# A change to a kernel

A Trainium2 kernel in Tile for eight cores. Each change is traced through the code before it is run; then its result is given, and at the end why.

## The inputs

From the reference program:

~~~python
kernel_name = 'mk_flamingo_gated_d1_seqx_r4_573a83'
~~~

The reference program's inputs, by name, type and shape, before any split over the cores:

~~~text
x: bfloat16 [16, 128, 256]
ctx_1024: bfloat16 [16, 128, 256]
g_xattn: bfloat16 [1]
g_ffn: bfloat16 [1]
L0_xattn_Wq: bfloat16 [256, 256]
L0_xattn_bq: bfloat16 [256]
L0_xattn_Wk: bfloat16 [256, 256]
L0_xattn_bk: bfloat16 [256]
L0_xattn_Wv: bfloat16 [256, 256]
L0_xattn_bv: bfloat16 [256]
L0_xattn_Wo: bfloat16 [256, 256]
L0_xattn_bo: bfloat16 [256]
L0_ffn_Wg: bfloat16 [256, 16]
L0_ffn_W1: bfloat16 [16, 256, 512]
L0_ffn_b1: bfloat16 [16, 512]
L0_ffn_W11: bfloat16 [16, 256, 512]
L0_ffn_b11: bfloat16 [16, 512]
L0_ffn_W2: bfloat16 [16, 512, 256]
L0_ffn_b2: bfloat16 [16, 256]
L0_ffn_Ws1: bfloat16 [256, 1024]
L0_ffn_bs1: bfloat16 [1024]
L0_ffn_Ws11: bfloat16 [256, 1024]
L0_ffn_bs11: bfloat16 [1024]
L0_ffn_Ws2: bfloat16 [1024, 256]
L0_ffn_bs2: bfloat16 [256]
~~~

## The kernel

This version passes the check below.

~~~python
import numpy as np
import concourse.bass as bass
import concourse.tile as tile
from concourse import mybir
from concourse.libnrt import (
    TRN2_NUM_CORES_PER_NODE as NODE,
    PhysicalAddress,
    get_dma_mask_from_physical,
    logical_to_physical_core_id,
)
from concourse.kernels.custom_comms.operand import DstId, remote_transfer
F32 = mybir.dt.float32
BF = mybir.dt.bfloat16
U16 = mybir.dt.uint16
U32 = mybir.dt.uint32
I32 = mybir.dt.int32
ALU = mybir.AluOpType
ACT = mybir.ActivationFunctionType
AX = mybir.AxisListType
C = 56
CAP = 56
NE = 16
G4 = 4
def input_shard_spec():
    a = ("core_a", "core_b", "hbm")
    return {"x": (a, None, None), "ctx_1024": (a, None, None)}
def _bf16_bits(a):
    return (np.ascontiguousarray(a, dtype=np.float32).view(np.uint32) >> 16).astype(np.uint16)
def kernel(tc, ins, outs):
    nc = tc.nc
    with tc.sbuf_pool(name="w", bufs=1) as wp, tc.sbuf_pool(name="s", bufs=1) as sp, \
            tc.psum_pool(name="ps", bufs=1) as pp:
        rx = [sp.tile([128, G4, 2, 2, C], BF, name=f"rx{i}") for i in range(2)]
        yr = [sp.tile([2 * C, 4, 256], BF, name=f"yr{i}") for i in range(2)]
        every = [sp.tile([128, 8, 256], BF, name=f"every{i}") for i in range(2)]
        with tc.collective(replica_groups=[list(range(8))], shared_outs=[t[:] for t in rx + yr + every], sems=8) as cc:
            with tc.manual_schedule():
                _body(tc, nc, ins, outs, wp, sp, pp, cc, rx, yr, every)
def _body(tc, nc, ins, outs, wp, sp, pp, cc, rx, yr, every):
    V, A, P, T, SP = nc.vector, nc.scalar, nc.gpsimd, nc.tensor, nc.sync
    out = outs[0]
    p = np.arange(128)
    cb_np = np.concatenate([(p[:, None] < p[None, :]), np.ones((128, 128)),
                            np.broadcast_to(np.arange(1, 129), (128, 128)), p[:, None]], 1)
    cf_np = np.concatenate([(p[:, None] // 16 % 4 == np.arange(8)[None, :]), np.broadcast_to(np.arange(16), (128, 16)),
                            np.broadcast_to(np.arange(1, 129), (128, 128))], 1).astype(np.float32)
    NB = cb_np.shape[1]
    cb_d = nc.inline_tensor(_bf16_bits(cb_np), name="cb16")
    cf_d = nc.inline_tensor(np.ascontiguousarray(cf_np), name="cf32")
    def st(shape, dt, name, bufs=None):
        if bufs:
            return sp.tile(shape, dt, name=name, tag=name, bufs=bufs)
        return sp.tile(shape, dt, name=name)
    def gen(dt=F32, tag="g", bufs=6):
        return pp.tile([128, 512] if dt == F32 else [128, 1024], dt, name=tag, tag=tag, bufs=bufs)
    def on_arms(f):
        for arm in tc.SwitchCoreId([mybir.EngineType.Pool], n=2 * NODE):
            phys_of = [logical_to_physical_core_id(lg, arm.node_id_4 & 1, trn_type="TRN2") for lg in range(NODE)]
            base = arm.logical % NODE
            base -= base % 8
            f(arm.logical % 8, phys_of[base:base + 8])
    def pick(ps, pd, n, taken):
        free = get_dma_mask_from_physical(ps, pd) & ~taken
        mine = [e for e in range(16) if free >> e & 1][:n]
        assert len(mine) == n
        return sum(1 << e for e in mine)
    def xfer(pd, mask, sem, src, dst):
        pa = PhysicalAddress.from_phys(pd)
        return remote_transfer(dst_ids=[DstId(rid=pa.rid, pnc=pa.pnc)], dma_engine_mask=mask, remote_sem=sem.sem, src=src, dst=dst)
    x = st([128, 2, 256], BF, "x")
    cx = st([128, 2, 256], BF, "cx")
    wraw = [st([128, 2, 256], BF, f"wraw{i}") for i in range(4)]
    cbu = st([128, NB], U16, "cb")
    idt = st([128, 128], BF, "idt")
    cf = st([128, 152], F32, "cf")
    cb, idb = cbu[:].bitcast(BF), idt[:]
    browa = st([128, 128], BF, "browa")
    browb = st([128, 128], BF, "browb")
    vpad = st([128, 256], BF, "vpad")
    gx = st([128, 2], BF, "gx")
    wg = st([128, 2, 16], BF, "wg")
    b2p = st([128, 256], BF, "b2p")
    b1p = st([128, 2, 512], BF, "b1p")
    qM = st([128, 2, 2, 256], BF, "qM")
    ws1 = wp.tile([128, 2, 1024], BF, name="ws1")
    ws11 = wp.tile([128, 2, 1024], BF, name="ws11")
    ws2 = wp.tile([128, 8, 256], BF, name="ws2")
    w1 = wp.tile([128, 4, 2, 512], BF, name="w1")
    w11 = wp.tile([128, 4, 2, 512], BF, name="w11")
    w2 = wp.tile([128, 4, 4, 256], BF, name="w2")
    wz = st([128, 128], BF, "wz")
    nhalf = st([128, 2], F32, "nhalf")
    G = st([128, 2, 128], BF, "G")
    msk = st([128, 2, 128], BF, "msk")
    va = st([128, 2, 16, 17], BF, "va")
    def wload(eng, i, n):
        eng.dma_start(out=wraw[i][:], in_=ins["L0_xattn_" + n][:, :].rearrange("(k p) d -> p k d", p=128))
    def rows(eng, dst, name):
        eng.dma_start(out=dst, in_=ins["L0_" + name][:].rearrange("(t p) -> t p", p=128))
    dmy = st([128, 1], F32, "dmy")
    V.memset(idt[:], 0.0)
    V.memset(wz[:], 0.0)
    P.affine_select(out=idb, in_=idb, compare_op=ALU.not_equal, fill=1.0, base=0, pattern=[[-1, 128]], channel_multiplier=1)
    V.memset(nhalf[:], -0.5)
    A.activation(dmy[:], nhalf[:, 0:1], ACT.Exp)
    V.memset(browa[:], 0.0)
    SP.dma_start(out=x[:], in_=ins["x"][:, :, :].rearrange("b t d -> t b d"))
    A.dma_start(out=cx[:], in_=ins["ctx_1024"][:, :, :].rearrange("b t d -> t b d"))
    wload(SP, 0, "Wk")
    wload(SP, 1, "Wq")
    rows(P, browa[2:4, :], "xattn_bk")
    rows(P, browa[0:2, :], "xattn_bq")
    SP.dma_start(out=cf[:, 0:24], in_=cf_d[:, 0:24])
    wload(SP, 2, "Wv")
    for t_ in (browb, vpad, b2p, G, msk):
        V.memset(t_[:], 0.0)
    V.memset(G[:, :, 16:17], 1.0)
    V.memset(va[:, :, :, 16:17], 1.0)
    V.memset(qM[:], 0.0)
    wload(SP, 3, "Wo")
    SP.dma_start(out=cbu[:], in_=cb_d[:, :])
    SP.dma_start(out=cf[:, 24:152], in_=cf_d[:, 24:152])
    SP.dma_start(out=gx[:, 0:1], in_=ins["g_xattn"][:].unsqueeze(0).to_broadcast([128, 1]))
    SP.dma_start(out=gx[:, 1:2], in_=ins["g_ffn"][:].unsqueeze(0).to_broadcast([128, 1]))
    SP.dma_start(out=wg[:], in_=ins["L0_ffn_Wg"][:, :].rearrange("(k p) e -> p k e", p=128))
    rows(SP, browb[0:8, :], "ffn_bs1")
    rows(SP, browb[8:16, :], "ffn_bs11")
    rows(SP, browb[48:50, :], "xattn_bv")
    rows(SP, browb[50:52, :], "xattn_bo")
    SP.dma_start(out=vpad[0:1, :], in_=ins["L0_xattn_bo"][:].unsqueeze(0))
    pid = SP.partition_id()
    e0 = (pid % G4) * 4
    for i, n in enumerate(["b1", "b11"]):
        SP.dma_start(out=browb[16 + 16 * i:32 + 16 * i, :], in_=ins["L0_ffn_" + n][bass.ds(e0, 4), :].rearrange("e (t p) -> (e t) p", p=128))
    SP.dma_start(out=ws1[:], in_=ins["L0_ffn_Ws1"][:, :].rearrange("(k p) h -> p k h", p=128))
    SP.dma_start(out=ws11[:], in_=ins["L0_ffn_Ws11"][:, :].rearrange("(k p) h -> p k h", p=128))
    SP.dma_start(out=ws2[:], in_=ins["L0_ffn_Ws2"][:, :].rearrange("(t p) d -> p t d", p=128))
    SP.dma_start(out=w1[:], in_=ins["L0_ffn_W1"][bass.ds(e0, 4)].rearrange("e (k p) h -> p e k h", p=128))
    SP.dma_start(out=w11[:], in_=ins["L0_ffn_W11"][bass.ds(e0, 4)].rearrange("e (k p) h -> p e k h", p=128))
    SP.dma_start(out=w2[:], in_=ins["L0_ffn_W2"][bass.ds(e0, 4)].rearrange("e (t p) d -> p e t d", p=128))
    SP.dma_start(out=b2p[0:16, :], in_=ins["L0_ffn_b2"][:, :])
    SP.dma_start(out=b2p[16:17, :], in_=ins["L0_ffn_bs2"][:].unsqueeze(0))
    tri_, ones_, iotac, ecol = (cb[:, 0:128], cb[:, 128:256], cb[:, 256:384], cb[:, 384:385])
    hmf, iota16, iotaf = cf[:, 0:8], cf[:, 8:24], cf[:, 24:152]
    wps = gen()
    def warm(n):
        for _ in range(n):
            T.matmul(wps[:].rearrange("p (r t) -> p r t", r=4), lhsT=wz[:], rhs=wz[:].unsqueeze(1).to_broadcast([128, 4, 128]), start=True, stop=True)
    warm(6)
    xn = st([128, 2, 256], BF, "xn")
    mva, rsa = st([128, 2, 2], F32, "mva"), st([128, 2], F32, "rsa")
    s6s = [st([128, 6], F32, f"s6{b}") for b in range(2)]
    for b in range(2):
        V.bn_stats(s6s[b][:], x[:, b, :])
    for b in range(2):
        V.bn_aggr(mva[:, b], s6s[b][:])
    V.tensor_scalar(rsa[:], mva[:, :, 1], 1e-5, None, op0=ALU.add)
    P.tensor_tensor(rsa[:], rsa[:], nhalf[:], op=ALU.pow)
    P.memset(b1p[:], 0.0)
    SP.dma_start(out=b1p[0:16, 0, :], in_=ins["L0_ffn_b1"][:, :])
    SP.dma_start(out=b1p[0:16, 1, :], in_=ins["L0_ffn_b11"][:, :])
    def tr4(src, dst, evac):
        t = gen(BF)
        for k in range(2):
            for o in range(2):
                T.transpose(t[:, k * 256 + o * 128:k * 256 + o * 128 + 128], src[:, o, k * 128:k * 128 + 128], idb)
        evac(dst[:], t[:, 0:512].rearrange("p (k t) -> p k t", k=2))
    wT = [st([128, 2, 256], BF, f"wT{i}") for i in range(4)]
    cT = st([128, 2, 256], BF, "cT")
    xT = st([128, 2, 256], BF, "xT")
    kT = st([128, 2, 256], BF, "kT")
    kM = st([128, 2, 4, 256], BF, "kM")
    bca = st([128, 4], F32, "bca")
    bvc = st([128, 2], BF, "bvc")
    def proj(wi, rhs, o):
        t = gen()
        for k in range(2):
            T.matmul(t[:, 0:256], lhsT=wT[wi][:, k, o * 128:o * 128 + 128], rhs=rhs[:, k, :], start=k == 0, stop=k == 1)
        return t
    tr4(wraw[0], wT[0], V.tensor_copy)
    tr4(cx, cT, A.copy)
    tr4(wraw[1], wT[1], A.copy)
    t = gen(BF)
    T.transpose(t[:, 0:128], browa[:], idb)
    for b in range(2):
        V.tensor_scalar(xn[:, b, :], x[:, b, :], mva[:, b, 0:1], rsa[:, b:b + 1], op0=ALU.subtract, op1=ALU.mult)
    V.tensor_copy(bca[:], t[:, 0:4])
    tk = [proj(0, cT, 0)]
    tr4(xn, xT, V.tensor_copy)
    tk.append(proj(0, cT, 1))
    warm(1)
    tq = [proj(1, xT, o) for o in range(2)]
    def k_out(o):
        A.activation(kT[:, o, :], tk[o][:, 0:256], ACT.Identity, bias=bca[:, 2 + o:3 + o])
    def q_out(o, f):
        h = slice(64 * f, 64 * f + 64)
        A.activation(qM[h, o, f, :], tq[o][h, 0:256], ACT.Identity, bias=bca[h, o:o + 1])
    k_out(0)
    q_out(0, 0)
    q_out(0, 1)
    k_out(1)
    def kmask(o, lo, hi):
        for h in range(4):
            V.tensor_scalar(kM[:, o, h, lo:hi], kT[:, o, lo:hi], hmf[:, h:h + 1], None, op0=ALU.mult)
    kmask(0, 0, 128)
    kmask(0, 128, 256)
    def vproj():
        tr4(wraw[2], wT[2], A.copy)
    def vproj2():
        t = gen()
        for b in range(2):
            for k in range(2):
                T.matmul(t[:, b * 256:b * 256 + 256], lhsT=cT[:, k, b * 128:b * 128 + 128], rhs=wT[2][:, k, :], start=k == 0, stop=k == 1)
        A.copy(va[:, :, :, 0:16], t[:].rearrange("p (b h d) -> p b h d", b=2, h=16))
    x1 = st([128, 2, 256], F32, "x1")
    tg = st([128, 2], F32, "tg")
    nms, pTs, aos = {}, {}, {}
    def s_max(i):
        b, g = divmod(i, 4)
        s_ps = gen()
        T.matmul(s_ps[:].rearrange("p (h t) -> p h t", h=4), lhsT=qM[:, g // 2, g % 2, b * 128:b * 128 + 128],
                 rhs=kM[:, g // 2, :, b * 128:b * 128 + 128], start=True, stop=True)
        nm = st([128, 4], BF, "nm", 4)
        V.tensor_reduce(nm[:], s_ps[:].rearrange("p (h t) -> p h t", h=4), axis=AX.X, op=ALU.max, negate=True)
        nms[i] = nm
    def s_exp(i):
        b, g = divmod(i, 4)
        stp = gen()
        for h in range(4):
            T.matmul(stp[:, h * 128:h * 128 + 128], lhsT=kM[:, g // 2, h, b * 128:b * 128 + 128],
                     rhs=qM[:, g // 2, g % 2, b * 128:b * 128 + 128], start=h == 0, stop=False, skip_group_check=True)
        for h in range(4):
            T.matmul(stp[:, h * 128:h * 128 + 128], lhsT=nms[i][:, h:h + 1].to_broadcast([128, 128]), rhs=idb, start=False, stop=h == 3, skip_group_check=True)
        pT = st([128, 4, 128], BF, "pT", 4)
        A.activation(pT[:], stp[:].rearrange("p (h t) -> p h t", h=4), ACT.Exp, scale=0.25)
        pTs[i] = pT
    def av(i):
        b, g = divmod(i, 4)
        if g == 0:
            aos[b] = gen(tag="ao", bufs=2)
        for h in range(4):
            hh = 4 * g + h
            T.matmul(aos[b][:, hh * 17:hh * 17 + 17], lhsT=pTs[i][:, h, :], rhs=va[:, b, hh, :], start=True, stop=True)
    ats, atT, ops = {}, {}, {}
    def norm(b):
        rec = st([128, 16], F32, "rec", 2)
        aov = aos[b][:, 0:272].rearrange("p (h d) -> p h d", d=17)
        V.reciprocal(rec[:], aov[:, :, 16])
        at = st([128, 16, 16], BF, "at", 2)
        V.tensor_tensor(at[:], aov[:, :, 0:16], rec[:].unsqueeze(2).to_broadcast([128, 16, 16]), op=ALU.mult)
        ats[b] = at
    xpb, obias = st([128, 2, 256], F32, "xpb"), st([128, 256], F32, "obias")
    def x_bias():
        t = gen()
        T.matmul(t[:, 0:256], lhsT=ones_, rhs=vpad[:], start=True, stop=False)
        for k in range(2):
            T.matmul(t[:, 0:256], lhsT=bvc[:, k:k + 1].to_broadcast([128, 128]), rhs=wT[3][:, k, :], start=False, stop=k == 1)
        A.activation(obias[:], t[:, 0:256], ACT.Identity, scale=tg[:, 0:1])
        P.tensor_tensor(xpb[:], x[:], obias[:].unsqueeze(1).to_broadcast([128, 2, 256]), op=ALU.add)
    def norm_t(b):
        t = gen(BF)
        for k in range(2):
            T.transpose(t[:, k * 128:k * 128 + 128], ats[b][:, 8 * k:8 * k + 8, :].rearrange("p h d -> p (h d)"), idb)
        aT = st([128, 2, 128], BF, "aT", 2)
        A.copy(aT[:], t[:, 0:256].rearrange("p (k t) -> p k t", k=2))
        atT[b] = aT
    def wo(b):
        ops[b] = gen()
        for k in range(2):
            T.matmul(ops[b][:, 0:256], lhsT=atT[b][:, k, :], rhs=wT[3][:, k, :], start=k == 0, stop=k == 1)
    def x1_nat(b):
        V.scalar_tensor_tensor(x1[:, b, :], ops[b][:, 0:256], tg[:, 0:1], xpb[:, b, :], op0=ALU.mult, op1=ALU.add)
    xTr = st([128, 2, 2, 128], F32, "xTr")
    tgb = st([128, 2], F32, "tgb")
    def x_raw_t():
        t = gen()
        for m in range(2):
            for k in range(2):
                T.matmul(t[:, m:m + 1], lhsT=wT[3][:, k, m * 128:m * 128 + 128], rhs=bvc[:, k:k + 1], start=k == 0, stop=k == 1)
        V.tensor_tensor(tgb[:], t[:, 0:2], bcb[:, 50:52], op=ALU.add)
        V.tensor_scalar(tgb[:], tgb[:], tg[:, 0:1], None, op0=ALU.mult)
        t = gen(BF)
        for m in range(2):
            for b in range(2):
                T.transpose(t[:, m * 256 + b * 128:m * 256 + b * 128 + 128], x[:, b, m * 128:m * 128 + 128], idb)
        return t
    def x_raw_t2(t):
        for m in range(2):
            A.activation(xTr[:, :, m, :], t[:, m * 256:m * 256 + 256].rearrange("p (b t) -> p b t", b=2), ACT.Identity, bias=tgb[:, m:m + 1])
    opT = {}
    def woT(b):
        t = gen()
        for m in range(2):
            for k in range(2):
                T.matmul(t[:, m * 128:m * 128 + 128], lhsT=wT[3][:, k, m * 128:m * 128 + 128], rhs=atT[b][:, k, :], start=k == 0, stop=k == 1)
        opT[b] = t
    def x1_tr(b):
        V.scalar_tensor_tensor(xfT[:, b], opT[b][:, 0:256].rearrange("p (m t) -> p m t", m=2), tg[:, 0:1], xTr[:, b], op0=ALU.mult, op1=ALU.add)
    xb = st([128, 2, 256], BF, "xb")
    xfT = st([128, 2, 2, 128], F32, "xfT")
    xbT = st([128, 2, 2, 128], BF, "xbT")
    oo = st([128, 2, 2, 16], BF, "oo")
    pos1 = st([128, 2, 16], BF, "pos1")
    wgf = st([128, 2, 16], F32, "wgf")
    S = st([128, 2, 16, C], BF, "S")
    Sg = st([128, 2, 16, C], BF, "Sg")
    mvb, rsb = st([128, 2, 2], F32, "mvb"), st([128, 2], F32, "rsb")
    lgs = {}
    m8t = st([128, 2, 8], F32, "m8t")
    def center_wg():
        t = gen()
        for k in range(2):
            T.matmul(t[:, 0:16], lhsT=ones_, rhs=wg[:, k, :], start=k == 0, stop=k == 1)
        V.scalar_tensor_tensor(wgf[:], t[:, 0:16].unsqueeze(1).to_broadcast([128, 2, 16]), -1 / 256, wg[:], op0=ALU.mult, op1=ALU.add)
    s6b = {}
    def ln2_s(b):
        s6b[b] = st([128, 6], F32, "s6b", 2)
        V.bn_stats(s6b[b][:], x1[:, b, :])
    def ln2_g(b):
        V.bn_aggr(mvb[:, b], s6b[b][:])
    def ln2_a(b):
        V.tensor_scalar(rsb[:, b:b + 1], mvb[:, b, 1:2], 1e-5, None, op0=ALU.add)
        P.tensor_tensor(rsb[:, b:b + 1], rsb[:, b:b + 1], nhalf[:, 0:1], op=ALU.pow)
    def ln2_b(b):
        V.tensor_scalar(xb[:, b, :], x1[:, b, :], mvb[:, b, 0:1], rsb[:, b:b + 1], op0=ALU.subtract, op1=ALU.mult)
    def xb_t(b):
        t = gen(BF)
        for k in range(2):
            T.transpose(t[:, k * 128:k * 128 + 128], xb[:, b, k * 128:k * 128 + 128], idb)
        A.copy(xbT[:, b], t[:, 0:256].rearrange("p (k t) -> p k t", k=2))
    def logits(b):
        lg = gen()
        for k in range(2):
            T.matmul(lg[:, 0:16], lhsT=xfT[:, b, k, :], rhs=wgf[:, k, :], start=k == 0, stop=k == 1)
        lgs[b] = lg
    i8s = {}
    def topk(b):
        V.max(m8t[:, b], lgs[b][:, 0:16])
    def topk2(b):
        i8s[b] = st([128, 8], U32, "i8", 2)
        V.max_index(i8s[b][:], m8t[:, b], lgs[b][:, 0:16])
    def topk3(b):
        V.tensor_tensor(oo[:, b], i8s[b][:, 0:2].unsqueeze(2).to_broadcast([128, 2, 16]), iota16.unsqueeze(1).to_broadcast([128, 2, 16]), op=ALU.is_equal)
    def topk4(b):
        V.tensor_tensor(msk[:, b, 0:16], oo[:, b, 0], oo[:, b, 1], op=ALU.add)
    pps = {}
    def position(b):
        t = gen()
        for k in range(2 * b):
            T.matmul(t[:, 0:16], lhsT=ones_, rhs=oo[:, 0, k], start=k == 0, stop=False)
        for k in range(2):
            T.matmul(t[:, 0:16], lhsT=tri_, rhs=oo[:, b, k], start=b == 0 and k == 0, stop=k == 1)
        pps[b] = t
    def position2(b):
        V.scalar_tensor_tensor(pos1[:, b, :], pps[b][:, 0:16], 1.0, msk[:, b, 0:16], op0=ALU.add, op1=ALU.mult)
    def build_S(b, c):
        V.tensor_tensor(S[:, b].rearrange("p (d l) s -> p d l s", d=4)[:, :, 2 * c:2 * c + 2],
                        pos1[:, b, :].rearrange("p (d l) -> p d l", d=4)[:, :, 2 * c:2 * c + 2].unsqueeze(3).to_broadcast([128, 4, 2, C]),
                        iotac[:, 0:C].unsqueeze(1).unsqueeze(1).to_broadcast([128, 4, 2, C]), op=ALU.is_equal)
    gk = st([128, 2, 2], F32, "gk")
    gd, gth = st([128, 2], F32, "gd"), st([128, 2], F32, "gth")
    go, ga = st([128, 2, 16], F32, "go"), st([128, 2, 16], F32, "ga")
    def gates_a():
        V.tensor_tensor(gd[:], m8t[:, :, 0], m8t[:, :, 1], op=ALU.subtract)
    def gates_c():
        V.tensor_scalar(gk[:, :, 0], gth[:], 0.5, 0.5, op0=ALU.mult, op1=ALU.add)
        V.tensor_scalar(gk[:, :, 1], gth[:], -0.5, 0.5, op0=ALU.mult, op1=ALU.add)
        P.tensor_tensor(go[:], oo[:, :, 1], gk[:, :, 1:2].to_broadcast([128, 2, 16]), op=ALU.mult)
        P.tensor_tensor(ga[:], oo[:, :, 0], gk[:, :, 0:1].to_broadcast([128, 2, 16]), op=ALU.mult)
        P.tensor_tensor(G[:, :, 0:16], go[:], ga[:], op=ALU.add)
    def build_Sg(b):
        P.tensor_tensor(Sg[:, b], S[:, b], G[:, b, 0:16].unsqueeze(2).to_broadcast([128, 16, C]), op=ALU.mult)
    bcb = st([128, 52], F32, "bcb")
    hs = st([128, 2, 8, 128], BF, "hs")
    def ffn1(dst, W1, W11, rhs, n, b1, b11, eng=None):
        t = gen()
        for k in range(2):
            T.matmul(t[:, 0:n], lhsT=W1(k), rhs=rhs(k), start=k == 0, stop=k == 1)
        for k in range(2):
            T.matmul(t[:, n:2 * n], lhsT=W11(k), rhs=rhs(k), start=k == 0, stop=k == 1)
        s = st([128, 256], BF, "sil", 4)
        A.activation(s[:, 0:n], t[:, 0:n], ACT.Silu, bias=b1)
        if eng is P:
            u = st([128, 128], BF, "gat", 4)
            A.activation(u[:], t[:, n:2 * n], ACT.Identity, bias=b11)
            P.tensor_tensor(dst, u[:], s[:, 0:n], op=ALU.mult)
        else:
            V.scalar_tensor_tensor(dst, t[:, n:2 * n], b11, s[:, 0:n], op0=ALU.add, op1=ALU.mult)
    def shared1(b, h, eng=None):
        ffn1(hs[:, b, h, :], lambda k: ws1[:, k, h * 128:h * 128 + 128], lambda k: ws11[:, k, h * 128:h * 128 + 128],
             lambda k: xbT[:, b, k, :], 128, bcb[:, h:h + 1], bcb[:, 8 + h:9 + h], eng)
    acc = []
    nb, bse = st([128, 4], F32, "nb"), st([128, 2], F32, "bse")
    nbb = st([128, 1], BF, "nbb")
    ux, tot = st([128, 16], F32, "ux"), st([128, 1], I32, "tot")
    def shared2(b, lo=0, hi=8):
        for h in range(lo, hi):
            T.matmul(acc[b][:, 0:256], lhsT=hs[:, b, h, :], rhs=ws2[:, h, :], start=h == 0, stop=False)
    gT = [st([128, 4, 2, 2, C], BF, f"gT{c}") for c in range(2)]
    gps = {}
    def gather(b, c):
        for m in range(2):
            if b == 0:
                gps[c, m] = gen()
            T.matmul(gps[c, m][:, 0:8 * C].rearrange("p (d l s) -> p d l s", d=4, l=2), lhsT=xb[:, b, m * 128:m * 128 + 128], rhs=S[:, b].rearrange("p (d l) s -> p d l s", d=4)[:, :, 2 * c:2 * c + 2], start=b == 0, stop=b == 1)
            if b == 1:
                (V.tensor_copy if c and not m else A.copy)(gT[c][:, :, m], gps[c, m][:, 0:8 * C].rearrange("p (d l s) -> p d l s", d=4, l=2))
    def dispatch(r, phys):
        base = r - r % 4
        for c in range(2):
            taken, tr = 0, []
            for d in range(4):
                mask = pick(phys[r], phys[base + d], 4, taken)
                taken |= mask
                tr.append(xfer(phys[base + d], mask, cc.sems[7 * c], gT[c][:, d].rearrange("p m l s -> p (m l s)"), rx[c][:, r % 4].rearrange("p m l s -> p (m l s)")))
            cc.remote_dma_fused(tr)
    for i in range(10):
        if i < 8:
            s_max(i)
        if i == 0:
            vproj()
            q_out(1, 0)
        if i == 1:
            kmask(1, 0, 256)
        if 1 <= i <= 8:
            s_exp(i - 1)
        if i == 1:
            q_out(1, 1)
            vproj2()
        if i == 1:
            A.activation(tg[:], gx[:], ACT.Tanh)
        if i >= 2:
            av(i - 2)
        if i == 2:
            tr4(wraw[3], wT[3], A.copy)
        if i == 3:
            center_wg()
            t = gen(BF)
            T.transpose(t[:, 0:128], browb[:], idb)
            A.copy(bcb[:], t[:, 0:52])
            V.tensor_copy(bvc[:], bcb[:, 48:50])
        if i == 4:
            xrt = x_raw_t()
        if i == 5:
            x_raw_t2(xrt)
            norm(0)
            x_bias()
        if i == 6:
            norm_t(0)
        if i == 7:
            woT(0)
            x1_tr(0)
            wo(0)
            x1_nat(0)
            ln2_s(0)
        if i == 8:
            A.activation(dmy[:], nhalf[:, 0:1], ACT.Silu)
            logits(0)
    ln2_g(0)
    topk(0)
    ln2_a(0)
    topk2(0)
    norm(1)
    topk3(0)
    ln2_b(0)
    topk4(0)
    warm(3)
    norm_t(1)
    position(0)
    warm(1)
    position2(0)
    build_S(0, 0)
    acc += [gen(tag="ao", bufs=2) for _ in range(2)]
    woT(1)
    wo(1)
    x1_tr(1)
    xb_t(0)
    x1_nat(1)
    warm(2)
    logits(1)
    ln2_s(1)
    shared1(0, 0, P)
    topk(1)
    ln2_g(1)
    topk2(1)
    ln2_a(1)
    topk3(1)
    topk4(1)
    shared1(0, 1, P)
    build_S(0, 1)
    position(1)
    cnt = gen()
    for b in range(2):
        T.matmul(cnt[:, 0:1], lhsT=msk[:, b, :], rhs=ones_[:, 0:1], start=b == 0, stop=b == 1)
    for h in range(2, 6):
        shared1(0, h, P)
    position2(1)
    build_S(1, 0)
    ln2_b(1)
    build_S(1, 1)
    V.tensor_scalar(nb[:, 0:1], cnt[:, 0:1], -float(CAP), 0.0, op0=ALU.add, op1=ALU.max)
    gates_a()
    V.tensor_scalar(nb[:, 1:2], nb[:, 0:1], 1 / 32, 0.484375, op0=ALU.mult, op1=ALU.add)
    V.tensor_tensor(gd[:], gd[:], rsb[:], op=ALU.mult)
    V.tensor_scalar(nb[:, 2:3], nb[:, 1:2], 8388608.0, -8388608.0, op0=ALU.add, op1=ALU.add)
    V.tensor_copy(nbb[:], nb[:, 2:3])
    gather(0, 0)
    gather(1, 0)
    gather(0, 1)
    gather(1, 1)
    on_arms(dispatch)
    A.activation(gth[:], gd[:], ACT.Tanh, scale=0.5)
    bs = gen()
    T.matmul(bs[:, 0:16], lhsT=nbb[:].to_broadcast([128, 128]), rhs=tri_[:, 0:16], start=True, stop=True)
    T.matmul(bs[:, 16:17], lhsT=tri_, rhs=nbb[:], start=True, stop=True)
    T.matmul(bs[:, 17:18], lhsT=ones_, rhs=nbb[:], start=True, stop=True)
    for c in range(2):
        cc.wait_inc(cc.sems[7 * c], 16, acquire=[rx[c][:]])
    xb_t(1)
    for h in range(6, 8):
        shared1(0, h)
    shared2(0, 0, 6)
    xs = st([128, 2, 16], F32, "xs")
    xo = st([128, 2, 16], F32, "xo")
    xk = st([128, 2, 3], F32, "xk")
    xw1 = [wp.tile([128, 2, 512], BF, name=f"xw1{j}") for j in range(4)]
    xw11 = [wp.tile([128, 2, 512], BF, name=f"xw11{j}") for j in range(4)]
    xw2 = [wp.tile([128, 4, 256], BF, name=f"xw2{j}") for j in range(4)]
    E1 = st([128, 128], BF, "E1")
    ea, eb = st([128, 128], BF, "ea"), st([128, 128], BF, "eb")
    eid = st([128, 4], I32, "eid")
    Se, Sge = st([128, 2, 128], BF, "Se"), st([128, 2, 128], BF, "Sge")
    gTe = st([128, 2, 128], BF, "gTe")
    he, sle = st([128, 4, 128], BF, "he"), st([128, 128], BF, "sle", 2)
    SgTe, yTe, ye = st([128, 2, 128], BF, "SgTe"), st([128, 2, 128], BF, "yTe"), st([128, 256], BF, "ye")
    eps = {}
    def x_plan_a():
        V.tensor_scalar(ea[:], iotaf, bse[:, 0:1], None, op0=ALU.is_gt)
    def x_plan_b():
        V.scalar_tensor_tensor(E1[:], iotaf, bse[:, 1:2], ea[:], op0=ALU.is_le, op1=ALU.mult)
    def x_plan_b2():
        eps[0] = gen()
        T.matmul(eps[0][:, 0:128], lhsT=ecol.to_broadcast([128, 128]), rhs=E1[:], start=True, stop=True)
    def x_plan_c():
        V.tensor_copy(eid[:], eps[0][:, 0:128].rearrange("p (j s) -> p j s", s=32)[:, :, 0])
        es = []
        for j in range(4):
            e = SP.value_load(eid[0:1, j:j + 1], min_val=0, max_val=NE - 1)
            es.append(e)
            SP.dma_start(out=xw1[j][:], in_=ins["L0_ffn_W1"][bass.ds(e, 1)].rearrange("e (k p) h -> p (e k) h", p=128))
            SP.dma_start(out=xw11[j][:], in_=ins["L0_ffn_W11"][bass.ds(e, 1)].rearrange("e (k p) h -> p (e k) h", p=128))
        for j, e in enumerate(es):
            SP.dma_start(out=xw2[j][:], in_=ins["L0_ffn_W2"][bass.ds(e, 1)].rearrange("e (t p) d -> p (e t) d", p=128))
    x_slots = [
        lambda: V.tensor_tensor(xs[:], pos1[:], ux[:].unsqueeze(1).to_broadcast([128, 2, 16]), op=ALU.add),
        lambda: V.scalar_tensor_tensor(xs[:], pos1[:], float(CAP), xs[:], op0=ALU.is_gt, op1=ALU.mult),
        lambda: V.tensor_tensor(xo[:], xs[:], oo[:, :, 0], op=ALU.mult),
        lambda: V.tensor_reduce(xk[:, :, 2], xs[:], axis=AX.X, op=ALU.add),
        lambda: V.tensor_reduce(xk[:, :, 0], xo[:], axis=AX.X, op=ALU.add),
        lambda: V.tensor_tensor(xk[:, :, 1], xk[:, :, 2], xk[:, :, 0], op=ALU.subtract),
    ]
    e0t, e1t = st([128, 2, 128], BF, "e0t"), st([128, 2, 128], BF, "e1t")
    def x_sel(b):
        it = iotaf
        V.tensor_scalar(e0t[:, b], it, xk[:, b, 0:1], None, op0=ALU.is_equal)
        V.tensor_scalar(e1t[:, b], it, xk[:, b, 1:2], None, op0=ALU.is_equal)
        P.tensor_tensor(Se[:, b], e0t[:, b], e1t[:, b], op=ALU.add)
        P.tensor_tensor(e0t[:, b], e0t[:, b], gk[:, b, 0:1].to_broadcast([128, 128]), op=ALU.mult)
        P.tensor_tensor(e1t[:, b], e1t[:, b], gk[:, b, 1:2].to_broadcast([128, 128]), op=ALU.mult)
        P.tensor_tensor(Sge[:, b], e0t[:, b], e1t[:, b], op=ALU.add)
    def x_gather():
        t = gen()
        for m in range(2):
            for b in range(2):
                T.matmul(t[:, m * 128:m * 128 + 128], lhsT=xb[:, b, m * 128:m * 128 + 128], rhs=Se[:, b], start=b == 0, stop=b == 1)
        A.copy(gTe[:], t[:, 0:256].rearrange("p (m s) -> p m s", m=2))
        t = gen(BF)
        for b in range(2):
            T.transpose(t[:, b * 128:b * 128 + 128], Sge[:, b], idb)
        V.tensor_copy(SgTe[:], t[:, 0:256].rearrange("p (b s) -> p b s", b=2))
    def x_ffn1(j):
        t = gen()
        for i, W in enumerate((xw1, xw11)):
            o = 128 * i
            T.matmul(t[:, o:o + 128], lhsT=b1p[:, i, j * 128:j * 128 + 128], rhs=E1[:], start=i == 0, stop=False, skip_group_check=True)
            for q in range(4):
                for k in range(2):
                    T.matmul(t[:, o + 32 * q:o + 32 * q + 32], lhsT=W[q][:, k, j * 128:j * 128 + 128], rhs=gTe[:, k, 32 * q:32 * q + 32],
                             start=False, stop=i == 1 and q == 3 and k == 1, skip_group_check=True)
        sl = st([128, 128], BF, "sle", 2)
        A.activation(sl[:], t[:, 0:128], ACT.Silu)
        V.tensor_tensor(he[:, j, :], t[:, 128:256], sl[:], op=ALU.mult)
    def x_ffn2():
        t = gen()
        for j in range(4):
            for q in range(4):
                for m in range(2):
                    T.matmul(t[:, m * 128 + 32 * q:m * 128 + 32 * q + 32], lhsT=xw2[q][:, j, m * 128:m * 128 + 128], rhs=he[:, j, 32 * q:32 * q + 32],
                             start=j == 0 and q == 0 and m == 0, stop=j == 3 and q == 3 and m == 1, skip_group_check=True)
        A.copy(yTe[:], t[:, 0:256].rearrange("p (m s) -> p m s", m=2))
    def x_ffn3():
        t = gen(BF)
        for m in range(2):
            T.transpose(t[:, m * 128:m * 128 + 128], yTe[:, m], idb)
        V.tensor_copy(ye[:], t[:, 0:256])
    V.tensor_scalar(bse[:, 0:1], bs[:, 16:17], 32.0, None, op0=ALU.mult)
    V.tensor_scalar(ux[:], bs[:, 0:16], 32.0, -float(CAP), op0=ALU.mult, op1=ALU.add)
    V.tensor_copy(tot[:], bs[:, 17:18])
    V.tensor_scalar(bse[:, 1:2], nb[:, 2:3], 32.0, bse[:, 0:1], op0=ALU.mult, op1=ALU.add)
    gates_c()
    build_Sg(0)
    build_Sg(1)
    x_plan_a()
    shared1(1, 0)
    x_slots[0]()
    x_plan_b()
    shared1(1, 1)
    x_slots[1]()
    shared1(1, 2)
    shared2(0, 6, 8)
    shared1(1, 3)
    x_slots[2]()
    x_slots[3]()
    shared1(1, 4)
    x_plan_b2()
    shared1(1, 5)
    x_plan_c()
    x_slots[4]()
    shared1(1, 6)
    x_slots[5]()
    shared1(1, 7)
    GT = st([128, 2, 128], BF, "GT")
    def gate_bias():
        t = gen(BF)
        for b in range(2):
            T.transpose(t[:, b * 128:b * 128 + 128], G[:, b, :], idb)
        V.tensor_copy(GT[:], t[:, 0:256].rearrange("p (b t) -> p b t", b=2))
    def gate_bias2():
        for b in range(2):
            T.matmul(acc[b][:, 0:256], lhsT=GT[:, b], rhs=b2p[:], start=False, stop=False)
    SgT = st([2 * C, 8, 256], BF, "SgT")
    def sgt(q):
        t = gen(BF)
        for j in range(2):
            for b in range(2):
                T.transpose(t[0:2 * C, j * 256 + b * 128:j * 256 + b * 128 + 128], Sg[:, b].rearrange("p e s -> p (e s)")[:, (2 * q + j) * 2 * C:(2 * q + j + 1) * 2 * C], idb)
        A.copy(SgT[:, 2 * q:2 * q + 2], t[0:2 * C, 0:512].rearrange("p (j t) -> p j t", j=2))
    ys = [st([2 * C, 2, 2, 256], BF, f"y{c}") for c in range(2)]
    def ret(half):
        def f(r, phys):
            first = r - r % 4
            taken, tr = 0, []
            for s in range(4):
                for par in range(2):
                    mask = pick(phys[r], phys[first + s], 2, taken)
                    taken |= mask
                    tr.append(xfer(phys[first + s], mask, cc.sems[1 + half], ys[s // 2][C * (s % 2):C * (s % 2) + C, half, par, :],
                                   yr[half][C * par:C * par + C, r % 4, :]))
            cc.remote_dma_fused(tr)
        on_arms(f)
    hx = {}
    def ex1(l, j):
        if j == 0:
            hx[l] = st([128, 4, 4 * C], BF, "h", 3)
        ffn1(hx[l][:, j, :], lambda k: w1[:, l, k, j * 128:j * 128 + 128], lambda k: w11[:, l, k, j * 128:j * 128 + 128],
             lambda k: rx[l // 2][:, :, k, l % 2, :], 4 * C, bcb[:, 16 + l * 4 + j:17 + l * 4 + j], bcb[:, 32 + l * 4 + j:33 + l * 4 + j])
    yps = {}
    def ex2(l):
        for c in range(2):
            yp = gen()
            for j in range(4):
                T.matmul(yp[0:2 * C, 0:256], lhsT=hx[l][:, j, c * 2 * C:c * 2 * C + 2 * C], rhs=w2[:, l, j, :], start=j == 0, stop=j == 3)
            yps[c] = yp
    def ex3(l):
        V.tensor_copy(ys[0][:, l // 2, l % 2, :], yps[0][0:2 * C, 0:256])
        A.copy(ys[1][:, l // 2, l % 2, :], yps[1][0:2 * C, 0:256])
    ex1(0, 0)
    ex1(0, 1)
    shared2(1)
    ex1(0, 2)
    ex1(0, 3)
    x_sel(0)
    ex1(1, 0)
    x_sel(1)
    ex1(1, 1)
    sgt(0)
    ex2(0)
    ex1(1, 2)
    ex3(0)
    gate_bias()
    ex1(1, 3)
    sgt(1)
    ex1(2, 0)
    ex1(2, 1)
    gate_bias2()
    sgt(2)
    ex2(1)
    ex1(2, 2)
    ex3(1)
    ret(0)
    ex1(2, 3)
    sgt(3)
    ex1(3, 0)
    x_gather()
    ex1(3, 1)
    ex2(2)
    ex1(3, 2)
    ex3(2)
    ex1(3, 3)
    x_ffn1(0)
    x_ffn1(1)
    ex2(3)
    ex3(3)
    ret(1)
    for half in range(2):
        cc.wait_inc(cc.sems[1 + half], 16, acquire=[yr[half][:]])
    def scatter(b, half):
        for q in range(4):
            T.matmul(acc[b][:, 0:256], lhsT=SgT[:, 2 * q + half, b * 128:b * 128 + 128], rhs=yr[half][:, q, :], start=False, stop=False)
    def x_scatter(b):
        T.matmul(acc[b][:, 0:256], lhsT=SgTe[:, b], rhs=ye[:], start=False, stop=True)
    x_ffn1(2)
    x_ffn1(3)
    scatter(0, 0)
    x_ffn2()
    scatter(1, 0)
    sTo, hTo = st([32, 2, 128], BF, "sTo"), st([128, 4, 32], BF, "hTo")
    slo, gTo = st([128, 4, 32], BF, "slo"), st([128, 2, 32], BF, "gTo")
    yTo, yo, eo = st([128, 2, 32], BF, "yTo"), st([32, 256], BF, "yo"), st([128, 32], BF, "eo")
    eo2 = st([128, 2, 32], BF, "eo2")
    so, sgo = st([128, 2, 32], BF, "so"), st([128, 2, 32], BF, "sgo")
    w1o, w11o, w2o = wp.tile([128, 2, 512], BF, name="w1o"), wp.tile([128, 2, 512], BF, name="w11o"), wp.tile([128, 4, 256], BF, name="w2o")
    n_extra = nc.values_load(tot[0:1, 0:1], min_val=0, max_val=16)
    with tc.If(n_extra > 4):
        it = iotaf[:, 0:32]
        V.tensor_scalar(bse[:], bse[:], -96.0, None, op0=ALU.add)
        V.tensor_scalar(xk[:], xk[:], -96.0, None, op0=ALU.add)
        with tc.For_i(4, n_extra):
            V.tensor_scalar(bse[:], bse[:], -32.0, None, op0=ALU.add)
            V.tensor_scalar(xk[:], xk[:], -32.0, None, op0=ALU.add)
            V.tensor_scalar(eo[:], it, bse[:, 0:1], None, op0=ALU.is_gt)
            V.scalar_tensor_tensor(eo[:], it, bse[:, 1:2], eo[:], op0=ALU.is_le, op1=ALU.mult)
            t = gen()
            T.matmul(t[:, 0:1], lhsT=ecol.to_broadcast([128, 128]), rhs=eo[:, 0:1], start=True, stop=True)
            V.tensor_copy(eid[:, 0:1], t[:, 0:1])
            e = SP.value_load(eid[0:1, 0:1], min_val=0, max_val=NE - 1)
            SP.dma_start(out=w1o[:], in_=ins["L0_ffn_W1"][bass.ds(e, 1)].rearrange("e (k p) h -> p (e k) h", p=128))
            SP.dma_start(out=w11o[:], in_=ins["L0_ffn_W11"][bass.ds(e, 1)].rearrange("e (k p) h -> p (e k) h", p=128))
            SP.dma_start(out=w2o[:], in_=ins["L0_ffn_W2"][bass.ds(e, 1)].rearrange("e (t p) d -> p (e t) d", p=128))
            for b in range(2):
                V.tensor_scalar(so[:, b], it, xk[:, b, 0:1], None, op0=ALU.is_equal)
                V.tensor_scalar(sgo[:, b], it, xk[:, b, 1:2], None, op0=ALU.is_equal)
                V.scalar_tensor_tensor(eo2[:, b], sgo[:, b], gk[:, b, 1:2], sgo[:, b], op0=ALU.mult, op1=ALU.mult)
                V.tensor_tensor(sgo[:, b], sgo[:, b], so[:, b], op=ALU.add)
                V.scalar_tensor_tensor(so[:, b], so[:, b], gk[:, b, 0:1], eo2[:, b], op0=ALU.mult, op1=ALU.add)
            t = gen()
            for m in range(2):
                for b in range(2):
                    T.matmul(t[:, m * 32:m * 32 + 32], lhsT=xb[:, b, m * 128:m * 128 + 128], rhs=sgo[:, b], start=b == 0, stop=b == 1)
            V.tensor_copy(gTo[:], t[:, 0:64].rearrange("p (m s) -> p m s", m=2))
            t = gen(BF)
            for b in range(2):
                T.transpose(t[0:32, b * 128:b * 128 + 128], so[:, b], idb)
            V.tensor_copy(sTo[:], t[0:32, 0:256].rearrange("p (b t) -> p b t", b=2))
            t = gen()
            for i, W in enumerate((w1o, w11o)):
                for j in range(4):
                    o = i * 128 + j * 32
                    T.matmul(t[:, o:o + 32], lhsT=b1p[:, i, j * 128:j * 128 + 128], rhs=eo[:], start=True, stop=False)
                    for k in range(2):
                        T.matmul(t[:, o:o + 32], lhsT=W[:, k, j * 128:j * 128 + 128], rhs=gTo[:, k], start=False, stop=k == 1)
            A.activation(slo[:], t[:, 0:128].rearrange("p (j s) -> p j s", j=4), ACT.Silu)
            V.tensor_tensor(hTo[:], t[:, 128:256].rearrange("p (j s) -> p j s", j=4), slo[:], op=ALU.mult)
            t = gen()
            for m in range(2):
                for j in range(4):
                    T.matmul(t[:, m * 32:m * 32 + 32], lhsT=w2o[:, j, m * 128:m * 128 + 128], rhs=hTo[:, j], start=j == 0, stop=j == 3)
            V.tensor_copy(yTo[:], t[:, 0:64].rearrange("p (m s) -> p m s", m=2))
            t = gen(BF)
            for m in range(2):
                T.transpose(t[0:32, m * 128:m * 128 + 128], yTo[:, m], idb)
            V.tensor_copy(yo[:], t[0:32, 0:256])
            for b in range(2):
                t = gen()
                T.matmul(t[:, 0:256], lhsT=sTo[:, b], rhs=yo[:], start=True, stop=True)
                V.scalar_tensor_tensor(x1[:, b, :], t[:, 0:256], tg[:, 1:2], x1[:, b, :], op0=ALU.mult, op1=ALU.add)
    x_ffn3()
    mine = st([128, 2, 256], BF, "mine")
    dst = out[:, :, :].rearrange("(r b) t d -> b t r d", b=2)
    def send(r, phys):
        for b in range(2):
            near, far = cc.sems[3 + 2 * b], cc.sems[4 + 2 * b]
            if r == 0:
                cc.wait_inc(near, 3 * 16, acquire=[every[b][:, 0:4]])
                cc.wait_inc(far, 4 * 8, acquire=[every[b][:, 4:8]])
            else:
                n = 16 if r < 4 else 8
                cc.remote_dma_fused([xfer(phys[0], pick(phys[r], phys[0], n, 0), near if r < 4 else far, mine[:, b, :], every[b][:, r, :])])
    for b in range(2):
        scatter(b, 1)
        x_scatter(b)
        V.scalar_tensor_tensor(mine[:, b, :], acc[b][:, 0:256], tg[:, 1:2], x1[:, b, :], op0=ALU.mult, op1=ALU.add)
    on_arms(send)
    for b in range(2):
        SP.dma_start(out=dst[b, :, 0, :], in_=mine[:, b], cond=pid == 0)
    for b in range(2):
        SP.dma_start(out=dst[b, :, 1:4, :], in_=every[b][:, 1:4], cond=pid == 0)
        SP.dma_start(out=dst[b, :, 4:8, :], in_=every[b][:, 4:8], cond=pid == 0)
~~~

## The check

Each version is built for the chip and then run in the instruction-level simulator with its race detector on. The run must end, and the outputs must be finite and agree with the reference within bounds. A version can fail by a data race, a semaphore race, a deadlock, NaN or inf, wrong values, a read of memory that it has not written, or a refusal by the build. The simulator fills memory that was never written with NaN and refuses most reads of bytes that still belong to an earlier tile. Tile gives a tile its slot at its first write; tiles of one tag take their slots in the order in which the code first writes them, while other ready work may be reordered; a deadlock over slots is found when the kernel is built.

## Change 1, to the kernel above

~~~diff
--- before.py
+++ after.py
@@ -51,7 +51,12 @@
         if bufs:
             return sp.tile(shape, dt, name=name, tag=name, bufs=bufs)
         return sp.tile(shape, dt, name=name)
-    def gen(dt=F32, tag="g", bufs=6):
+    rings, turn = {"g": range(6), "s": (0, 1), "t": (2, 3)}, {"g": 0, "s": 0, "t": 0}
+    def gen(dt=F32, tag="g", bufs=1):
+        if tag in rings:
+            i = rings[tag][turn[tag] % len(rings[tag])]
+            turn[tag] += 1
+            tag = f"g{i}"
         return pp.tile([128, 512] if dt == F32 else [128, 1024], dt, name=tag, tag=tag, bufs=bufs)
     def on_arms(f):
         for arm in tc.SwitchCoreId([mybir.EngineType.Pool], n=2 * NODE):
@@ -185,8 +190,8 @@
     for b in range(2):
         V.tensor_scalar(xn[:, b, :], x[:, b, :], mva[:, b, 0:1], rsa[:, b:b + 1], op0=ALU.subtract, op1=ALU.mult)
     V.tensor_copy(bca[:], t[:, 0:4])
+    tr4(xn, xT, V.tensor_copy)
     tk = [proj(0, cT, 0)]
-    tr4(xn, xT, V.tensor_copy)
     tk.append(proj(0, cT, 1))
     warm(1)
     tq = [proj(1, xT, o) for o in range(2)]
@@ -217,7 +222,7 @@
     nms, pTs, aos = {}, {}, {}
     def s_max(i):
         b, g = divmod(i, 4)
-        s_ps = gen()
+        s_ps = gen(tag="s")
         T.matmul(s_ps[:].rearrange("p (h t) -> p h t", h=4), lhsT=qM[:, g // 2, g % 2, b * 128:b * 128 + 128],
                  rhs=kM[:, g // 2, :, b * 128:b * 128 + 128], start=True, stop=True)
         nm = st([128, 4], BF, "nm", 4)
@@ -225,7 +230,7 @@
         nms[i] = nm
     def s_exp(i):
         b, g = divmod(i, 4)
-        stp = gen()
+        stp = gen(tag="t")
         for h in range(4):
             T.matmul(stp[:, h * 128:h * 128 + 128], lhsT=kM[:, g // 2, h, b * 128:b * 128 + 128],
                      rhs=qM[:, g // 2, g % 2, b * 128:b * 128 + 128], start=h == 0, stop=False, skip_group_check=True)
@@ -414,23 +419,24 @@
                 taken |= mask
                 tr.append(xfer(phys[base + d], mask, cc.sems[7 * c], gT[c][:, d].rearrange("p m l s -> p (m l s)"), rx[c][:, r % 4].rearrange("p m l s -> p (m l s)")))
             cc.remote_dma_fused(tr)
+    rings["g"], turn["g"] = (4, 5), 0
+    order = (0, 1, 4, 2, 3, 5, 6, 7)
     for i in range(10):
         if i < 8:
-            s_max(i)
+            s_max(order[i])
         if i == 0:
             vproj()
             q_out(1, 0)
         if i == 1:
             kmask(1, 0, 256)
         if 1 <= i <= 8:
-            s_exp(i - 1)
+            s_exp(order[i - 1])
         if i == 1:
             q_out(1, 1)
             vproj2()
-        if i == 1:
             A.activation(tg[:], gx[:], ACT.Tanh)
         if i >= 2:
-            av(i - 2)
+            av(order[i - 2])
         if i == 2:
             tr4(wraw[3], wT[3], A.copy)
         if i == 3:
@@ -443,19 +449,20 @@
             xrt = x_raw_t()
         if i == 5:
             x_raw_t2(xrt)
-            norm(0)
             x_bias()
         if i == 6:
+            norm(0)
+        if i == 7:
             norm_t(0)
-        if i == 7:
+        if i == 8:
             woT(0)
             x1_tr(0)
             wo(0)
             x1_nat(0)
             ln2_s(0)
-        if i == 8:
             A.activation(dmy[:], nhalf[:, 0:1], ACT.Silu)
-            logits(0)
+    rings["g"] = range(6)
+    logits(0)
     ln2_g(0)
     topk(0)
     ln2_a(0)
~~~

### Trace

1. The hunks, in order.
 - `gen`: `bufs` goes from 6 to 1. The tags "g", "s" and "t" are renamed by a counter to `g0`..`g5`. "s" maps to g0/g1, "t" to g2/g3, and "g" to all six. "ao" is untouched.
 - The xn transpose `tr4(xn, xT, V.tensor_copy)` moves ahead of `proj(0, cT, 0)`.
 - `s_max` draws from "s" and `s_exp` from "t".
 - Before the attention loop, `rings["g"]` becomes (4, 5) with its turn at 0, and `order = (0, 1, 4, 2, 3, 5, 6, 7)` drives `s_max`, `s_exp` and `av`.
 - Two `if i == 1` blocks are merged.
 - `norm(0)` moves to trip 6, `norm_t(0)` to 7, and the Wo block to 8. `logits(0)` moves behind the loop, after `rings["g"]` is restored to `range(6)`.

2. PSUM space. Each tile is [128, 512] fp32 or [128, 1024] bf16, so 2048 bytes per partition, one bank. Six tags of one buffer plus "ao" with `bufs=2` make 8 banks. The Trainium skill's PSUM page gives 8 banks per partition, so the total fits exactly. The two "ao" callers pass `bufs=2` themselves, and "ao" is not in `rings`, so its name is kept.

3. Order of heads. `divmod(4, 4)` gives b=1, g=0. At trip 2, `s_max(4)` reads `qM[:, 0, 0, 128:256]` and `kM[:, 0, :, 128:256]`. `q_out(0, 0)` and `q_out(0, 1)` wrote the former; `kmask(0, 128, 256)` wrote the latter. All stand before the loop. Trip 3 runs `s_max(2)`, with o=1: `kmask(1, 0, 256)` and `q_out(1, 0)` ran in trips 1 and 0. Trip 4 runs `s_max(3)`, which needs `q_out(1, 1)` from trip 1. Closed.

4. `av` order. Trips 2 to 9 take items 0, 1, 4, 2, 3, 5, 6, 7. Does `aos[1]` exist before items 5, 6 and 7? Item 4 has g == 0 and creates it at trip 4. Is `aos[0]` complete at `norm(0)`? Item 3 is done at trip 6, and `norm(0)` stands after it in that trip. `norm_t(0)` follows at 7 and `woT(0)` at 8. The `acc` tiles of "ao" come after `norm(1)`, so both old tiles have had their last reader. Closed. `nm` and `pT` have 4 buffers, and each tile is consumed one trip after it is written. Closed.

5. The merged `if i == 1` runs `A.activation(tg[:], gx[:], ACT.Tanh)` once, as before. `tg` is first read at `x_raw_t` in trip 4 and `x_bias` in trip 5. Closed.

6. Banks before the loop, counted by `turn["g"]`:
 - turn 0: `wps = gen()` → g0
 - turn 1: `tr4(wraw[0], ...)` → g1
 - turn 2: `tr4(cx, ...)` → g2
 - turn 3: `tr4(wraw[1], ...)` → g3
 - turn 4: the `browa` transpose → g4
 - turn 5: `tr4(xn, ...)` → g5
 - turn 6: `proj(0, cT, 0)`, which is `tk[0]` → g0
 - turn 7: `tk[1]` → g1
 - turns 8 and 9: `tq[0]`, `tq[1]` → g2, g3

7. Is g0 free when `tk[0]` is first written? Its first tile is `wps`, first written by `warm(6)` just after its allocation. `warm` writes `wps[:]` at every call. The later calls are `warm(1)` right after `tk.append(...)`, then `warm(3)`, `warm(1)` and `warm(2)` behind the loop. So `wps` is not finished at turn 6: its last accessor is the `warm(2)` after `x1_nat(1)`. Tile's release of a tile depends on all its accessors.

8. Could `tk[0]` take another slot? Before the change, tag "g" had six interchangeable slots: `wps` kept one until the last `warm`, and the other tiles used the remaining five. Now tag g0 has `bufs=1`, and `tk[0]` carries that tag alone. It can only wait for the release of `wps`.

9. Can that release come first? The `proj` matmuls and the `warm` matmuls are all `T.matmul`. The PSUM page states that matmuls start and complete in program order. `warm(1)` stands behind `proj(0, cT, 0)` in the text, and the last `warm(2)` stands behind the whole loop.

10. Would a reordering, with all `warm` calls hoisted, break the cycle? The body is inside `tc.manual_schedule()`, whose details are not printed. The `warm` matmuls read only `wz`, so no data would stop a hoist. Against it, hoisting would need a scheduler to pull PE instructions past hundreds of others under a schedule declared manual. In written order the wait is circular: `tk[0]` waits for `wps` to be released, the release waits for `warm(2)`, and `warm(2)` stands behind the matmuls of `tk[0]` on the same engine. The suspicion holds.

11. Does the original order of `tr4(xn, ...)` matter? Without that move, turn 6 would be the xn transpose, in g0 as well. The moved line does not create the cycle. The loop's "s" ring would meet the same tile at `s_max(0)`.

12. The remaining ring places, taken without `wps`.
 - `s_max(0)` in g0 follows `k_out(0)`, and `s_max(1)` in g1 follows `k_out(1)`.
 - `s_exp(0)` in g2 follows both reads of `tq[0]`.
 - `s_exp(1)` in g3 is at trip 2, after `q_out(1, 1)` of trip 1.
 - `xrt` is drawn at trip 4 and read first thing in trip 5's block, before `x_bias` draws another bank.
 - `cnt` is followed by four `shared1` tiles before `nb` reads it, and the ring returns to its bank only at the sixth draw.
 - `bs` is read after three further draws.
 - `yps` and `eps[0]` are read within two or three draws.
 No second cycle appears.

13. Weighing. Operands, shapes, the order of heads and the bank total all hold. The single-buffer tag g0 is owned by `wps` until the last `warm(2)`, while `tk[0]`, and later the `s_max` tiles, need it earlier in the same PE stream. The clash does not depend on timing, and it is met while slots are assigned, so before any simulated value. The forecast is a slot deadlock found at the build. The one uncertainty is how the unseen scheduler might treat the free-standing `warm` writes.

Verdict before the run: it deadlocks (chance of passing: 8 in 100).

### Result

The version deadlocked.

~~~text
concourse.bass_interp.DeadlockException: Deadlock detected!
Tile g0_250 (needed by I-251, InstMatmult from kernel.py::183) is waiting for a slot of tag 'g0' (without tag= or offset=, a tile's tag is its name) of pool 'ps' (bufs=1); all of that tag's slots are held by g0_190.
If the tiles on a line above must be live at the same time, raise bufs= for their tag or give some of them another tag.
Core 0, ins I-252, InstMatmult from kernel.py::183 deadlocked waiting for instruction I-251, InstMatmult from kernel.py::183 to start in instruction I-252
Core 0, ins I-254, InstMatmult from kernel.py::183 deadlocked waiting for instruction I-252, InstMatmult from kernel.py::183 to start in instruction I-254
Core 0, ins I-256, InstMatmult from kernel.py::153 deadlocked waiting for instruction I-255, InstMatmult from kernel.py::183 to start in instruction I-256
Core 0, ins I-258, InstMatmult from kernel.py::183 deadlocked waiting for instruction I-256, InstMatmult from kernel.py::153 to start in instruction I-258
Core 0, ins I-263, InstActivation from kernel.py::199 deadlocked waiting for instruction I-252, InstMatmult from kernel.py::183 to complete in instruction I-263
Core 0, ins I-264, InstActivation from kernel.py::202 deadlocked waiting for instruction I-259, InstMatmult from kernels/t
~~~

## Trying a fix

Steps 7 to 10 found it: `g0_190` is `wps`, `g0_250` is `tk[0]`, and I-251 is its first `proj` matmul. Each `warm` call needs its own draw; starting "g" at 1 then puts `tq[1]` in g5, clear of `vproj` in g4 and `s_exp(0)` in g2.

~~~diff
--- before.py
+++ after.py
@@ -52,5 +52,5 @@
             return sp.tile(shape, dt, name=name, tag=name, bufs=bufs)
         return sp.tile(shape, dt, name=name)
-    rings, turn = {"g": range(6), "s": (0, 1), "t": (2, 3)}, {"g": 0, "s": 0, "t": 0}
+    rings, turn = {"g": range(6), "s": (0, 1), "t": (2, 3)}, {"g": 1, "s": 0, "t": 0}
     def gen(dt=F32, tag="g", bufs=1):
         if tag in rings:
@@ -148,6 +148,6 @@
     tri_, ones_, iotac, ecol = (cb[:, 0:128], cb[:, 128:256], cb[:, 256:384], cb[:, 384:385])
     hmf, iota16, iotaf = cf[:, 0:8], cf[:, 8:24], cf[:, 24:152]
-    wps = gen()
     def warm(n):
+        wps = gen()
         for _ in range(n):
             T.matmul(wps[:].rearrange("p (r t) -> p r t", r=4), lhsT=wz[:], rhs=wz[:].unsqueeze(1).to_broadcast([128, 4, 128]), start=True, stop=True)
~~~

No warm tile outlives its call. `tk` takes g1 and g2, the middle warm g3, `tq` g4 and g5. `vproj` follows both reads of `tq[0]`; `vproj2` follows `q_out(1, 1)`. Extra draws shift later places, but every tile is read before the sixth further draw. The total stays at 8 banks. The remaining risk is a miscounted reader or a fault the early stop hid, which weighs little. Chance of passing: 90 in 100.

The patched version passed the check.

The run confirms that the two lines together cure the fault; start 1 was not tested alone, nor was the patched version run on a chip. The forecast's "before the sixth further draw" fits only the six-place ring: the loop's g4/g5 ring returns at the second, and its tiles are read by then. Given up: a `warm` group can now wait for its bank's previous reader. By count, start 5 would also serve, with `tq` in g2 and g3.

## Why change 1 failed

A slot is released only when every accessor of its tile is done, and a tile that can use that slot alone must wait for it. If a later accessor stands behind the waiting write on the same engine, and that engine keeps the written order, as under `tc.manual_schedule()` here, the wait is circular. The release rule comes from the description of Tile. Before the change the six slots were interchangeable: one long-lived tile could keep a slot while the others took the remaining five.

On a chip. The build stops while the instructions are being ordered, so no program exists and nothing reaches a chip.

The trace in hindsight. The forecast was right. Steps 6 to 9, with step 10's written order under `tc.manual_schedule()`, decided it and hold. The failing run settles step 10's doubt about hoisting the `warm` calls, which rested on the unprinted workings of `tc.manual_schedule()`.

Step 3 is false in one detail: `q_out(0, 1)` did not write any of `qM[:, 0, 0, 128:256]`, since it writes `qM[64:128, 0, 1, :]`. `q_out(0, 0)` wrote partitions 0 to 63 of that slice and `V.memset(qM[:], 0.0)` left the rest zero. Both stand before the loop, so the conclusion stands.

Step 12 found no second cycle for the rotation without the added draws. The failing run cannot show that, and the patched version has a different rotation, so its pass does not test it either.

To carry over. When a shared pool tag with several buffers is split into single-buffer tags chosen by rotation, list every tile that is still read or written later on. Where the rotation returns to its tag before its last access, check that this access does not wait, through engine order or data, for the first write of the new tile. Count the rotation again after any repair that adds draws.
